# A change to a kernel

A Trainium2 kernel in raw Bass. Each change is traced through the code before it is run; then its result is given, and at the end why.

## The inputs

From the reference program:

~~~python
kernel_name = 'mk_gnn_resnorm_d1_gnn_r8_74b01e'
_drawn_inputs = setup_inputs
def setup_inputs(seed: int=0):
    np.random.seed(seed)
    _w = jnp.asarray
    def _rec_inputs():
        import jax
        import jax.numpy as jnp
        _gk = jax.random.key(seed)
        x = -8.776e-05 + 1 * jax.random.normal(jax.random.fold_in(_gk, 1), (6250, 256), jnp.float32)
        src = jax.random.randint(jax.random.fold_in(_gk, 2), (100000,), 0, 6250, jnp.int32)
        dst = jax.random.randint(jax.random.fold_in(_gk, 3), (100000,), 0, 6250, jnp.int32)
        _o = jnp.argsort(dst, stable=True)
        src = src[_o]
        dst = dst[_o]
        edge_type_16 = jax.random.randint(jax.random.fold_in(_gk, 12), (100000,), 0, 16, jnp.int32)
        edge_weight1 = jax.random.uniform(jax.random.fold_in(_gk, 13), (100000, 1), jnp.float32, 0.0, 0.999998)
        return (x, src, dst, edge_type_16, edge_weight1)
    x, src, dst, edge_type_16, edge_weight1 = _rec_inputs()
    def _L0_gnn_setup():
        import jax, jax.numpy as jnp
        import numpy as np
        N_NODES = 2500
        N_EDGES = 40000
        NUM_RELS = 16
        IN_FEAT = 256
        OUT_FEAT = 256
        key = jax.random.key(seed)
        k_h, k_w, k_n, k_s, k_d, k_r = jax.random.split(key, 6)
        h = jax.random.normal(k_h, (N_NODES, IN_FEAT), dtype=jnp.float32)
        weight = jax.random.normal(k_w, (NUM_RELS, IN_FEAT, OUT_FEAT), dtype=jnp.float32)
        norm = jax.random.uniform(k_n, (N_EDGES, 1), dtype=jnp.float32)
        src = jax.random.randint(k_s, (N_EDGES,), 0, N_NODES, dtype=jnp.int32)
        dst = jax.random.randint(k_d, (N_EDGES,), 0, N_NODES, dtype=jnp.int32)
        rel_type = jax.random.randint(k_r, (N_EDGES,), 0, NUM_RELS, dtype=jnp.int32)
        return {'h': h, 'weight': weight, 'norm': norm, 'src': src, 'dst': dst, 'rel_type': rel_type}
    _L0_gnn_all = _L0_gnn_setup()
    _L0_gnn_in = {k: v for k, v in _L0_gnn_all.items() if k in ('weight',)}
    del _L0_gnn_all
    return {'x': x, 'src': src, 'dst': dst, 'edge_type_16': edge_type_16, 'edge_weight1': edge_weight1, 'L0_gnn_weight': _L0_gnn_in['weight']}
def setup_inputs(seed=0):
    import zlib
    import numpy as np
    out = dict(_drawn_inputs(seed))
    spreads = {}
    factors = {}
    for name, (base, spread) in spreads.items():
        noise = np.random.default_rng([zlib.crc32(name.encode()), seed]).standard_normal(out[name].shape)
        drawn = base * np.exp(spread * noise) if base else spread * noise
        out[name] = jnp.asarray(drawn.astype(out[name].dtype))
    for name, factor in factors.items():
        out[name] = (out[name] * factor).astype(out[name].dtype)
    return out
~~~

## The kernel

This version passes the check below. Parts that the changes do not touch are left out, as marked.

~~~python
import concourse.bass as bass
from concourse import mybir
from contextlib import ExitStack
P = 128
EPS = 1e-5
BLOCK = 14
SEG = (3, 3, 4, 4)
def after(eng, sem, value):
    if not isinstance(value, int) or value > 0:
        eng.wait_ge(sem, value)
def resnorm_gnn(nc, x_cols, weight, src_lanes, rel_lanes, dst_lanes, norm_lanes,
                dst_blocks, out):
    f32, f32r, i32, bf16 = mybir.dt.float32, mybir.dt.float32r, mybir.dt.int32, mybir.dt.bfloat16
    ALU, ACT, AX = mybir.AluOpType, mybir.ActivationFunctionType, mybir.AxisListType
    NODES, F = out.shape
    RELS = 2 * weight.shape[0]
    TILES = x_cols.shape[1] // P
    HALVES = F // P
    PAIRS = RELS // 2
    STAGES = len(SEG)
    STAGE_RELS = RELS // STAGES
    STAGE_PAIRS = PAIRS // STAGES
    STAGE_ROWS = TILES * P * STAGE_RELS
    REL_BITS = STAGE_RELS.bit_length() - 1
    CHUNKS = src_lanes.shape[1]
    BLOCKS = CHUNKS // BLOCK
    SEG_START = [sum(SEG[:s]) for s in range(STAGES + 1)]
    GMAX = max(SEG)
    GROUPS = STAGES * BLOCKS
    RING = 4
# ... lines 31 to 37 stand in the diff
    SORT_BATCHES = BLOCKS // BATCH_BLOCKS
    VCOLS = VALUES * BLOCK
    SLICE = 8
    SCOLS = SLICE * STAGES * BLOCK
    BATCH = 4
    BATCHES = TILES // BATCH
# ... lines 44 to 50 stand in the diff
    first_dram = nc.dram_tensor("first_dram", [BLOCKS, 1], i32).ap()
# ... lines 52 to 68 stand in the diff
            return ctx.enter_context(nc.sbuf_tensor(name, shape, dt))
        def sem(name):
            return ctx.enter_context(nc.semaphore(name))
        w_split = sb("w_split", [P, 2, PAIRS, HALVES, 2 * F], f32r)
        stage = sb("stage", [P, XRING, TROW], f32)
        x_raw = sb("x_raw", [P, XRING, HALVES, P], f32)
        x_split = sb("x_split", [P, XRING, 2, HALVES, P], f32r)
        rows = sb("rows", [P, RING * GMAX, F], f32)
        w_raw = rows[:, :, :].rearrange("p (a s) (h n) -> p a (s h n)", a=4, h=2)
        W_RING = 4
        val = rows[:, :, :].rearrange("p s f -> p (s f)").bitcast(bf16)[:, 0:CHUNKS * VALUES].rearrange(
            "p (b v c) -> p b v c", v=VALUES, c=BLOCK)
        msg = sb("msg", [P, 2, 2, GMAX, F], f32r)
        onehot = sb("onehot", [P, 2, GMAX, P], f32r)
        acc = sb("acc", [P, HALVES, (TILES + 1) * P], f32)
        PAD = RING * GMAX
        row_s = sb("row_s", [P, CHUNKS + PAD], i32)
        norm_s = sb("norm_s", [P, CHUNKS + PAD], f32)
        off_s = sb("off_s", [P, CHUNKS + PAD], f32)
# ... lines 88 to 92 left out
        window_base = sb("window_base", [P, TILES], f32)
        ident = sb("ident", [P, P], f32)
        first_all = sb("first_all", [P, BLOCKS], i32)
        span = sb("span", [BLOCKS, 3], i32)
        further_col = sb("further_col", [BLOCKS, 1], i32)
# ... lines 98 to 116 left out
        def part(k, dt=f32, n=1):
# ... lines 118 to 126 left out
        lane_each = part(2, bf16, 2)[:, 0:P * BLOCK].rearrange("p (n c) -> p n c", c=BLOCK)
        slot_each = part(2, bf16, 2)[:, P * BLOCK:(P + BLOCK) * BLOCK].rearrange("p (s c) -> p s c", c=BLOCK)
        moved = part(4, n=VALUES).rearrange("p (b v c) -> p b v c", v=VALUES, c=BLOCK)
        high_f, packed_i, mlow_i, mdst_f, mnorm_f = part(11), part(12, i32), part(13, i32), part(14), part(15)
        dst_g = flat[0:BLOCKS, 13 * CHUNKS:13 * CHUNKS + BLOCK * P].bitcast(i32)
        hot = lane_hot[:, :, :, :].rearrange("p a n c -> p (a n c)")[:, 0:BLOCKS * STAGES * BLOCK].rearrange(
            "p (b q c) -> p b q c", q=STAGES, c=BLOCK)
# ... lines 134 to 139 left out
        psum = ctx.enter_context(nc.psum_tensor("psum", [P, 8, 2 * F], f32))
        bank = [psum[:, k, :] for k in range(8)]
        SUM_BANKS = 4
        w_in = [sem(f"w_in{k}") for k in range(W_RING)]
        x_in = [sem(f"x_in{b}") for b in range(XRING)]
        stored = [sem(f"stored{b}") for b in range(XRING)]
        gathered = [sem(f"gathered{b}") for b in range(RING * GMAX)]
        w_hi_done, w_lo_done = sem("w_hi_done"), sem("w_lo_done")
        x_hi_done, x_lo_done = sem("x_hi_done"), sem("x_lo_done")
# ... lines 149 to 155 stand in the diff
        placed_done, permuted, moved_done, sorted_done = sem("placed_done"), sem("permuted"), sem("moved_done"), sem("sorted_done")
        row_now_done, norm_now_done, off_now_done = sem("row_now_done"), sem("norm_now_done"), sem("off_now_done")
        pool_passed = sem("pool_passed")
        hi_done, lo_done = sem("hi_done"), sem("lo_done")
        dst_rel_done = sem("dst_rel_done")
        onehot_first, onehot_more = sem("onehot_first"), sem("onehot_more")
        sum_first, sum_more = sem("sum_first"), sem("sum_more")
        all_added, acc_done, turned = sem("all_added"), sem("acc_done"), sem("turned")
        stats_done, aggr_done, std_done, rstd_done = sem("stats_done"), sem("aggr_done"), sem("std_done"), sem("rstd_done")
        shift_done, stats_seen = sem("shift_done"), sem("stats_seen")
        norm_dve, norm_act = sem("norm_dve"), sem("norm_act")
        out_done = [sem("out_done0"), sem("out_done1")]
        block = ctx.enter_context(nc.Block())
        def col(t, i, n=1):
            return t[:, bass.ds(i, n)]
        def chunk(s, beta, j=0):
            return BLOCKS * SEG_START[s] + SEG[s] * beta + j
        def gather_uses(s, u, it, j):
            per_round = ROUND_GROUPS // RING
            return sum(ROUNDS * per_round for n in SEG[:s] if n > j) + per_round * it + u // RING
        @block.sync
# ... lines 177 to 203 stand in the diff
                    sp.wait_ge(w_lo_done, k - W_RING + 1)
# ... lines 205 to 211 stand in the diff
            sp.wait_ge(span_out, 32)
            sp.dma_start(first_all[:, :], first_dram.rearrange("g a -> a g").to_broadcast([P, BLOCKS])).then_inc(ranges_in, 16)
# ... lines 214 to 230 stand in the diff
                sp.dma_start(out[bass.ds(q * BATCH * P, BATCH * P), :].rearrange("(t p) f -> p t f", p=P),
                             out_sb[:, b * BATCH:(b + 1) * BATCH, :]).then_inc(out_done[b], 16)
            with sp.Fori(0, BATCHES // 2) as i:
                store_out(2 * i, 0)
                store_out(2 * i + 1, 1)
            sp.wait_ge(norm_dve, (BATCH // 2) * BATCHES + 1)
            sp.dma_start(out[(TILES - 1) * P:NODES, :], out_sb[0:LAST, 0, :]).then_inc(out_done[0], 16)
            sp.wait_ge(out_done[0], 16 * (BATCHES // 2 + 1))
            sp.wait_ge(out_done[1], 16 * (BATCHES // 2))
        @block.gpsimd
        def _(pool):
# ... lines 242 to 249 left out
            for s in range(STAGES):
                pool.memset(need[:, s:s + 1], float(SEG_START[s + 1] * P if s + 1 < STAGES else 0)).then_inc(consts, 1)
            pool.iota(slot_b[:, :], pattern=[[1, BLOCK]], base=0, channel_multiplier=0,
# ... lines 253 to 257 left out
            pool.iota(window_base[:, :], pattern=[[P, TILES]], base=0, channel_multiplier=0,
                      allow_small_or_imprecise_dtypes=True).then_inc(consts, 1)
            pool.memset(eps[:, :], EPS).then_inc(consts, 1)
            pool.memset(row_s[:, CHUNKS:], 0).then_inc(consts, 1)
            pool.memset(norm_s[:, CHUNKS:], 0.0).then_inc(consts, 1)
            pool.memset(off_s[:, CHUNKS:], 0.0).then_inc(consts, 1)
            def split_rest(m, b):
                pool.wait_ge(x_hi_done, m + 1)
# ... lines 266 to 285 stand in the diff
            def gather(s, it, u, stages):
                beta = ROUND_GROUPS * it + u
                after(pool, lo_done, BLOCKS * s + beta - RING + 1)
                pool.wait_ge(row_now_done, BLOCKS * s + beta + 1)
                pool.sem_inc(pool_passed, 1)
                for j in range(SEG[s]):
                    k = (u % RING) * GMAX + j
                    pool.indirect_dma_start(
                        out=rows[:, k, :], out_offset=None, in_=table[0:stages * STAGE_ROWS, :],
                        in_offset=bass.IndirectOffsetOnAxis(ap=row_now[:, u * GMAX + j:u * GMAX + j + 1], axis=0),
# ... lines 296 to 298 left out
            def segment(s, stages):
                wait_tables(stages - 1)
                if s == 0:
                    for u in range(ROUND_GROUPS):
                        gather(s, 0, u, stages)
                with pool.Fori(1 if s == 0 else 0, ROUNDS) as it:
                    for u in range(ROUND_GROUPS):
# ... lines 306 to 314 left out
        def _(act):
            for dst_t, src_t in ((rel_i, rel_lanes), (src_i, src_lanes), (dst_i, dst_lanes), (norm_f, norm_lanes)):
                act.dma_start(dst_t, src_t[:, :]).then_inc(edges_in, 16)
            act.dma_start(dst_g, dst_blocks[:, :]).then_inc(dst_g_in, 16)
            def split_leading(m, b, used):
                act.wait_ge(x_in[b], 16 * (used + 1))
# ... lines 321 to 345 stand in the diff
                nc.scalar.activation(moved[:, bass.ds(q * BATCH_BLOCKS, BATCH_BLOCKS)].rearrange("p b v c -> p (b v c)"),
                                     bank[SUM_BANKS + b][:, 0:BATCH_BLOCKS * VCOLS], ACT.Copy).then_inc(moved_done, 1)
            with act.Fori(0, 7) as it:
                for half in range(2):
                    transform(1, it, 2 * half)
                    transform(1, it, 2 * half + 1)
                    keep_moved(2 * it + half, half)
            def name_rows(c, r):
                act.copy(row_now[:, r * GMAX:(r + 1) * GMAX], col(row_s, c, GMAX)).then_inc(row_now_done, 1)
                act.copy(norm_now[:, r * GMAX:(r + 1) * GMAX], col(norm_s, c, GMAX)).then_inc(norm_now_done, 1)
                act.copy(off_now[:, r * GMAX:(r + 1) * GMAX], col(off_s, c, GMAX)).then_inc(off_now_done, 1)
            def scale(s, it, u):
                beta = ROUND_GROUPS * it + u
                g = BLOCKS * s + beta
                act.wait_ge(norm_now_done, g + 1)
                act.wait_ge(onehot_first, g + 1)
                for j in range(SEG[s]):
                    k = (u % RING) * GMAX + j
                    act.wait_ge(gathered[k], 16 * (gather_uses(s, u, it, j) + 1))
                    nc.scalar.activation(msg[:, u % 2, 0, j, :], rows[:, k, :], ACT.Copy,
                                         scale=norm_now[:, u * GMAX + j:u * GMAX + j + 1]).then_inc(hi_done, 1)
                if isinstance(beta, int) and beta + RING >= BLOCKS and s + 1 < STAGES:
                    c = chunk(s + 1, beta + RING - BLOCKS)
# ... lines 369 to 397 stand in the diff
                for s in range(STAGES - 1):
                    segment(s, True)
            segment(STAGES - 1, False)
            def normalise(q, b, uses, tiles):
# ... lines 402 to 409 left out
                for t in range(1, BATCH, 2):
                    nc.scalar.activation(out_sb[:, b * BATCH + t, :], bank[b * BATCH + t][:, 0:F], ACT.Identity,
# ... lines 412 to 414 left out
            with act.Fori(1, BATCHES // 2) as i:
# ... lines 416 to 418 left out
        @block.vector
        def _(dve):
            chain = [0]
            def link(instruction):
# ... lines 423 to 430 stand in the diff
                dve.wait_ge(w_hi_done, k + 1)
                nc.vector.tensor_tensor(w_split[:, 1, k].rearrange("p h n -> p (h n)"), w_raw[:, k % W_RING],
                                        w_split[:, 0, k].rearrange("p h n -> p (h n)").bitcast(f32),
                                        ALU.subtract).then_inc(w_lo_done, 1)
            def blocks(t):
                return t.rearrange("p (b c) -> p b c", c=BLOCK)
# ... lines 437 to 440 left out
            link(V.memset(goes_on, 1.0))
            V.memset(goes_on.rearrange("p (b n) -> p b n", n=STAGES * BLOCK)[:, :, 0:1], 0.0)
            link(V.tensor_single_scalar(key_i, rel_i, REL_BITS, ALU.arith_shift_right))
            key_blocks = key_i.rearrange("p (b c) -> p b c", c=BLOCK)
            for q in range(STAGES):
                V.tensor_single_scalar(hot[:, :, q, :], key_blocks, float(q), ALU.is_equal).then_inc(hot_done, 1)
# ... lines 447 to 452 left out
            V.tensor_single_scalar(further_col[:, :], span[:, 2:3], P.bit_length() - 1,
                                   ALU.arith_shift_right).then_inc(span_done, 1)
            link(V.tensor_single_scalar(low_i, rel_i, STAGE_RELS - 1, ALU.bitwise_and))
            link(V.scalar_tensor_tensor(out=srow_i, in0=src_i, scalar=float(STAGE_RELS), in1=low_i,
                                        op0=ALU.mult, op1=ALU.add))
            link(V.scalar_tensor_tensor(out=row_i, in0=key_i, scalar=float(STAGE_ROWS), in1=srow_i,
                                        op0=ALU.mult, op1=ALU.add))
            link(V.tensor_single_scalar(dlow_i, dst_i, P - 1, ALU.bitwise_and))
            link(V.tensor_single_scalar(dhi_i, dst_i, P.bit_length() - 1, ALU.arith_shift_right))
# ... lines 462 to 473 left out
            for i in range(BLOCKS // SLICE):
# ... lines 475 to 482 left out
                link(V.tensor_reduce(pos_f[:, i * SLICE * BLOCK:(i + 1) * SLICE * BLOCK].rearrange("p (b c) -> p b c", c=BLOCK),
                                     ranks.rearrange("p (b q c) -> p b c q", q=STAGES, c=BLOCK), AX.X, ALU.add))
                dve.sem_inc(ranked_done, 1)
            link(V.tensor_reduce(least[:, :], cum[:, :, :].rearrange("p b q -> p q b"), AX.X, ALU.min))
            link(V.tensor_tensor(short[:, :], least[:, :], need[:, :], ALU.is_lt))
            V.tensor_reduce(late[:, :], short[:, :], AX.X, ALU.max).then_inc(late_done, 1)
            link(V.tensor_copy(pos_i, pos_f))
            link(V.tensor_single_scalar(plane_i, pos_i, P - 1, ALU.bitwise_and))
            link(V.tensor_single_scalar(pslot_i, pos_i, P.bit_length() - 1, ALU.arith_shift_right))
            V.tensor_copy(lane_each, lane_b[:, :].rearrange("p (n a) -> p n a", a=1).to_broadcast([P, P, BLOCK]))
            V.tensor_copy(slot_each, slot_b[:, :].rearrange("p (n a) -> p n a", a=1).to_broadcast([P, BLOCK, BLOCK]))
            link(V.tensor_copy(plane_b, plane_i))
            link(V.tensor_copy(pslot_b, pslot_i))
            def place_batch(q):
                after(dve, placed_done, BATCH_BLOCKS * q)
                V.tensor_tensor(slot_hot, col(pslot_b, q * BATCH_BLOCKS * BLOCK, BATCH_BLOCKS * BLOCK).rearrange(
                                    "p (e a c) -> p e a c", a=1, c=BLOCK).to_broadcast([P, BATCH_BLOCKS, BLOCK, BLOCK]),
                                slot_each.rearrange("p (a s) c -> p a s c", a=1).to_broadcast(
                                    [P, BATCH_BLOCKS, BLOCK, BLOCK]),
                                ALU.is_equal).then_inc(slots_done, 1)
                for e in range(BATCH_BLOCKS):
                    n = BATCH_BLOCKS * q + e
                    after(dve, permuted, n - 1)
                    V.tensor_tensor(lane_hot[:, e % 2], col(plane_b, n * BLOCK, BLOCK).rearrange(
                                        "p (a c) -> p a c", a=1).to_broadcast([P, P, BLOCK]),
                                    lane_each, ALU.is_equal).then_inc(lanes_done, 1)
                    dve.wait_ge(slots_done, q + 1)
                    V.tensor_tensor(placed[:, e % 2],
                                    slot_hot[:, e:e + 1].to_broadcast([P, VALUES, BLOCK, BLOCK]),
                                    val[:, bass.ds(n, 1)].rearrange("p b v c -> p (b v) c").rearrange(
                                        "p v (a c) -> p v a c", a=1).to_broadcast([P, VALUES, BLOCK, BLOCK]),
                                    ALU.mult).then_inc(placed_done, 1)
# ... lines 515 to 542 stand in the diff
                V.tensor_tensor(onehot[:, b, 0:n, :],
                                lane[:, :].rearrange("p (a n) -> p a n", a=1).to_broadcast([P, n, P]),
                                offsets.rearrange("p (g a) -> p g a", a=1).to_broadcast([P, n, P]),
                                ALU.is_equal).then_inc(opened, 1)
            def add_window(node, b):
                place = acc[:, :, bass.ds(node, P)]
                V.tensor_tensor(place, place, psum[:, SUM_BANKS + HALVES * b:SUM_BANKS + HALVES * (b + 1), 0:P],
                                ALU.add).then_inc(acc_done, 1)
            def open_group(g, slot, n):
                dve.wait_ge(off_now_done, g + 1)
                lane_is(off_now[:, slot * GMAX:slot * GMAX + n], slot % 2, n, onehot_first)
            def split_group(s, it, u):
                beta = ROUND_GROUPS * it + u
                for j in range(SEG[s]):
                    dve.wait_ge(hi_done, chunk(s, beta, j + 1))
                    k = (u % RING) * GMAX + j
                    split = V.scalar_tensor_tensor(out=msg[:, u % 2, 1, j, :], in0=rows[:, k, :],
                                                   scalar=norm_now[:, u * GMAX + j:u * GMAX + j + 1],
                                                   in1=msg[:, u % 2, 0, j, :].bitcast(f32),
                                                   op0=ALU.mult, op1=ALU.subtract)
                split.then_inc(lo_done, 1)
            def find_group(g):
                node = dve.value_load(first[0:1, bass.ds(g, 1)], min_val=0, max_val=NODES - 1)
                windows = dve.value_load(further[0:1, bass.ds(g, 1)], min_val=0, max_val=TILES - 1)
                return node, windows, dve.snap(more) + g
            def finish_group(g, slot, node, windows, added):
                b = slot % 2
                dve.wait_ge(sum_first, g + 1)
                if not isinstance(g, int) or g > 0:
                    dve.wait_ge(acc_done, added)
                add_window(node, b)
                with dve.If(windows > 0):
                    with dve.Fori(1, windows + 1) as w:
                        V.tensor_scalar(dst_rel[:, :], off_now[:, slot * GMAX:(slot + 1) * GMAX], col(window_base, w),
# ... lines 577 to 584 left out
            def group(s, it, u):
                g = BLOCKS * s + ROUND_GROUPS * it + u
                begins = isinstance(g, int) and g == 0
                if not begins:
                    place = find_group(g - 1)
                split_group(s, it, u)
                if not begins:
                    finish_group(g - 1, (u - 1) % NAMED, *place)
# ... lines 593 to 618 stand in the diff
                for s in range(STAGES - 1):
                    segment(s, True)
            segment(STAGES - 1, False)
            finish_group(GROUPS - 1, NAMED - 1, *find_group(GROUPS - 1))
            dve.wait_ge(acc_done, dve.snap(more) + GROUPS)
            dve.sem_inc(all_added, 1)
            def normalise(q, b, uses, tiles):
                for t in range(tiles):
                    dve.wait_ge(turned, q * BATCH + t + 1)
                    nc.vector.bn_stats(stats[:, b, t, :], bank[b * BATCH + t][:, 0:F]).then_inc(stats_done, 1)
                dve.wait_ge(stats_done, q * BATCH + tiles)
                dve.sem_inc(stats_seen, 1)
# ... lines 631 to 635 left out
                nc.vector.scalar_tensor_tensor(out=shift[:, b, 0:tiles], in0=mean_var[:, b, 0:tiles, 0], scalar=-1.0,
                                               in1=rstd[:, b, 0:tiles], op0=ALU.mult, op1=ALU.mult).then_inc(shift_done, 1)
                if uses is not None:
                    dve.wait_ge(out_done[b], 16 * uses)
                for t in range(0, tiles, 2):
                    nc.vector.tensor_scalar(out_sb[:, b * BATCH + t, :], bank[b * BATCH + t][:, 0:F],
                                            mean_var[:, b, t, 0:1], rstd[:, b, t:t + 1],
                                            ALU.subtract, ALU.mult).then_inc(norm_dve, 1)
            normalise(0, 0, None, BATCH)
            normalise(1, 1, None, BATCH)
            with dve.Fori(1, BATCHES // 2) as i:
                normalise(2 * i, 0, i, BATCH)
                normalise(2 * i + 1, 1, i, BATCH)
# ... lines 649 to 670 stand in the diff
                b = SUM_BANKS + 2 * (i % 2)
                after(pe, ranked_done, i - 1)
                slice_hot = hot[:, i * SLICE:(i + 1) * SLICE].rearrange("p b q c -> p (b q c)")
# ... lines 674 to 682 stand in the diff
                for e in range(BATCH_BLOCKS):
                    pe.wait_ge(placed_done, BATCH_BLOCKS * q + e + 1)
                    for c in range(BLOCK):
                        last = nc.tensor.matmul(bank[SUM_BANKS + b][:, e * VCOLS:(e + 1) * VCOLS],
                                                lane_hot[:, e % 2, :, c],
                                                placed[:, e % 2, :, :, c].rearrange("p v s -> p (v s)"),
                                                start=c == 0, stop=c == BLOCK - 1, skip_group_check=True)
                    last.then_inc(permuted, 1)
            def sort_round(it):
                for half in range(2):
                    permute(2 * it + half, half)
# ... lines 694 to 701 stand in the diff
                for j in range(n):
                    for h in range(HALVES):
                        for a in range(2):
                            last = nc.tensor.matmul(psum[:, SUM_BANKS + HALVES * b + h, 0:P],
# ... lines 706 to 708 left out
                last.then_inc(done, 1)
            def group(s, it, u):
                g = BLOCKS * s + ROUND_GROUPS * it + u
                windows = pe.value_load(further[0:1, bass.ds(g, 1)], min_val=0, max_val=TILES - 1)
                pe.wait_ge(lo_done, g + 1)
                sum_group(u % 2, SEG[s], sum_first)
                with pe.If(windows > 0):
                    with pe.Fori(1, windows + 1):
                        pe.reg_add(more, more, 1)
                        pe.wait_ge(onehot_more, pe.snap(more))
                        sum_group(u % 2, SEG[s], sum_more)
            pe.wait_ge(moved_done, SORT_BATCHES)
            pe.wait_ge(ranges_in, 16 * (1 + 2 * STAGES))
# ... lines 722 to 737 stand in the diff
                for s in range(STAGES - 1):
                    segment(s, True)
            segment(STAGES - 1, False)
            def turn(q, b, tiles, first):
                for t in range(tiles):
                    if not first:
                        pe.wait_ge(norm_act if t % 2 else norm_dve, (BATCH // 2) * (q - 2) + t // 2 + 1)
                    for h in range(HALVES):
                        last = nc.tensor.transpose(bank[b * BATCH + t][:, h * P:(h + 1) * P],
                                                   acc[:, h, bass.ds((q * BATCH + t) * P, P)], ident[:, :])
                    last.then_inc(turned, 1)
# ... lines 749 to 753 left out
def kernel(x, src, dst, edge_type_16, edge_weight1, L0_gnn_weight):
# ... lines 755 to 762 left out
    chunks = -(-edges // (P * BLOCK)) * BLOCK
# ... lines 764 to 787 left out
~~~

## The check

Each version is built for the chip and then run in the instruction-level simulator with its race detector on. The run must end, and the outputs must be finite and agree with the reference within bounds. A version can fail by a data race, a semaphore race, a deadlock, NaN or inf, wrong values, a read of memory that it has not written, or a refusal by the build. The simulator fills memory that was never written with NaN and refuses most reads of bytes that still belong to an earlier tile.

## Change 1, to the kernel above

~~~diff
--- before.py
+++ after.py
@@ -31,7 +31,6 @@
     NAMED = 2 * RING
     ROUNDS = 7
     ROUND_GROUPS = BLOCKS // ROUNDS
-    ROUND_TILES = TILES // ROUNDS
     XRING = 4
     VALUES = 7
     BATCH_BLOCKS = 4
@@ -44,7 +43,7 @@
     TROW = STAGE_RELS * F
     LAST = NODES - (TILES - 1) * P
     CONSTS = 10 + STAGES
-    assert TILES == ROUNDS * ROUND_TILES and BLOCKS == ROUNDS * ROUND_GROUPS == SLICE * ROUNDS
+    assert BLOCKS == ROUNDS * ROUND_GROUPS == SLICE * ROUNDS
     assert ROUND_GROUPS == NAMED
     assert TILES % (2 * BATCH) == 1 and RELS * TILES * P * P < 1 << 24 and SEG_START[-1] == BLOCK
     table = nc.dram_tensor("table", [STAGES * STAGE_ROWS, F], f32).ap()
@@ -52,17 +51,45 @@
     further_dram = nc.dram_tensor("further_dram", [BLOCKS, 1], i32).ap()
     table_tiles = table.rearrange("(t p r) f -> t p (r f)", p=P, r=STAGE_RELS)
     xc = x_cols.rearrange("(h p) n -> p h n", p=P)
-    ROUND_SETS = [(3, 7), (7, 4)] + [(7, 7)] * (STAGES - 1)
-    def slot_uses(length, slot):
-        return len(range(slot, length, XRING))
+    PARTS = [(0, 3, 7), (0, 7, 4), (1, 1, 8),
+             (1, 5, 8), (1, 1, 1), (2, 1, 7),
+             (2, 5, 8), (2, 1, 2), (3, 1, 6),
+             (3, 5, 8), (3, 1, 3)]
+    STEPS = STAGES * TILES
+    assert [sum(n * k for q, n, k in PARTS if q == s) for s in range(STAGES)] == [TILES] * STAGES
+    PARTS.append((STAGES, 1, 1))
+    LEAD = 2
+    LOOP = [3, 6, 9]
+    LAST_ROUND = [[(p, 0, u) for p in parts for u in range(PARTS[p][2])] for parts in ((4, 5), (7, 8), (10,))]
+    def beside_groups(s, it):
+        if not isinstance(it, int) or it < ROUNDS - 2:
+            return [(LOOP[s], it, u) for u in range(PARTS[LOOP[s]][2])]
+        return LAST_ROUND[s] if it == ROUNDS - 2 else []
+    SLOT_START = [0] + [sum(n * k for _, n, k in PARTS[1:p]) % XRING for p in range(1, len(PARTS))]
+    def slot(part, u):
+        return (SLOT_START[part] + u) % XRING
+    def slot_next(part, u):
+        return (u + 1) % PARTS[0][2] % XRING if part == 0 else slot(part, u + 1)
+    def slot_uses(part, b):
+        return len(range((b - SLOT_START[part]) % XRING, PARTS[part][2], XRING))
     def step(part, it, u):
-        length = ROUND_SETS[part][1]
-        before = sum(n * k for n, k in ROUND_SETS[:part])
-        used = sum(n * slot_uses(k, u % XRING) for n, k in ROUND_SETS[:part])
-        return before + length * it + u, used + slot_uses(length, u % XRING) * it + u // XRING
-    STAGE_END_USES = [[sum(n * slot_uses(k, b) for n, k in ROUND_SETS[:s + 2]) for b in range(XRING)]
+        b = slot(part, u)
+        before = sum(n * k for _, n, k in PARTS[:part])
+        used = sum(PARTS[p][1] * slot_uses(p, b) for p in range(part))
+        return before + PARTS[part][2] * it + u, used + slot_uses(part, b) * it + u // XRING
+    def advance(part, it, u, by):
+        u += by
+        while u >= PARTS[part][2]:
+            u -= PARTS[part][2]
+            if not isinstance(it, int) or it + 1 < PARTS[part][1]:
+                it = it + 1
+            elif part + 1 < len(PARTS):
+                part, it = part + 1, 0
+            else:
+                return None
+        return part, it, u
+    STAGE_END_USES = [[sum(n * slot_uses(p, b) for p, (q, n, _) in enumerate(PARTS) if q <= s) for b in range(XRING)]
                       for s in range(STAGES)]
-    STEPS = STAGES * TILES
     ctx = ExitStack()
     with ctx:
         def sb(name, shape, dt):
@@ -149,7 +176,7 @@
         bank_done, evac_done = sem("bank_done"), sem("evac_done")
         edges_in, dst_g_in, acc_in = sem("edges_in"), sem("dst_g_in"), sem("acc_in")
         made, consts, span_done, span_out, ranges_in = sem("made"), sem("consts"), sem("span_done"), sem("span_out"), sem("ranges_in")
-        acc_tail, sort_steps = sem("acc_tail"), sem("sort_steps")
+        sort_steps = sem("sort_steps")
         hot_done, totals_done, late_done = sem("hot_done"), sem("totals_done"), sem("late_done")
         ranked_done = sem("ranked_done")
         slots_done, lanes_done = sem("slots_done"), sem("lanes_done")
@@ -177,27 +204,30 @@
         def _(sp):
             def load_x(part, it, u):
                 m, _ = step(part, it, u)
-                tile = m % TILES if isinstance(m, int) else m - max(part - 1, 0) * TILES
-                sp.dma_start(x_raw[:, u % XRING], xc[:, :, bass.ds(tile * P, P)]).then_inc(x_in[u % XRING], 16)
+                b = slot(part, u)
+                tile = m % TILES if isinstance(m, int) else m - PARTS[part][0] * TILES
+                sp.dma_start(x_raw[:, b], xc[:, :, bass.ds(tile * P, P)]).then_inc(x_in[b], 16)
             def next_use(part, it, u):
-                rounds, length = ROUND_SETS[part]
-                if u + XRING < length:
-                    return part, it, u + XRING
-                if isinstance(it, int) and it + 1 == rounds:
-                    return (part + 1, 0, u % XRING) if part + 1 < len(ROUND_SETS) else None
-                return part, it + 1, u % XRING
-            def run(part, it, s):
-                for u in range(ROUND_SETS[part][1]):
+                distance = XRING
+                if part == 0 and u + XRING >= PARTS[0][2]:
+                    distance = PARTS[0][2] - u + u % XRING
+                return advance(part, it, u, distance)
+            def run(part, it):
+                for u in range(PARTS[part][2]):
                     m, _ = step(part, it, u)
                     after(sp, x_lo_done, m + 1)
                     use = next_use(part, it, u)
                     if use is not None:
                         load_x(*use)
-                    elif u % XRING == 0:
-                        sp.dma_start(x_raw[:, 0], xc[:, :, 0:P]).then_inc(x_in[0], 16)
                     after(sp, evac_done, STAGE_PAIRS * (m + 1))
                     sp.dma_start(table_tiles[bass.ds(m, 1)].rearrange("a p n -> (a p) n"),
-                                 stage[:, u % XRING]).then_inc(stored[u % XRING], 16)
+                                 stage[:, slot(part, u)]).then_inc(stored[slot(part, u)], 16)
+            def run_part(part):
+                rounds = PARTS[part][1]
+                if rounds > 1:
+                    with sp.Fori(0, rounds - 1) as it:
+                        run(part, it)
+                run(part, rounds - 1)
             load_x(0, 0, 0)
             for k in range(PAIRS):
                 if k >= W_RING:
@@ -205,7 +235,7 @@
                 sp.dma_start(w_raw[:, k % W_RING], weight[k]).then_inc(w_in[k % W_RING], 16)
                 if 0 < k < XRING:
                     load_x(0, 0, k)
-            run(0, 0, 0)
+            run(0, 0)
             sp.wait_ge(span_done, 4)
             sp.dma_start(first_dram[:, :], span[:, 0:1]).then_inc(span_out, 16)
             sp.dma_start(further_dram[:, :], further_col[:, :]).then_inc(span_out, 16)
@@ -214,17 +244,13 @@
             for s in range(STAGES):
                 sp.dma_start(first[:, s * BLOCKS:(s + 1) * BLOCKS], first_dram.rearrange("g a -> a g")).then_inc(ranges_in, 16)
                 sp.dma_start(further[:, s * BLOCKS:(s + 1) * BLOCKS], further_dram.rearrange("g a -> a g")).then_inc(ranges_in, 16)
-            run(0, 1, 0)
-            run(0, 2, 0)
-            with sp.Fori(0, 6) as it:
-                run(1, it, 0)
-            run(1, 6, 0)
-            sp.wait_ge(sorted_done, 1)
+            run(0, 1)
+            run(0, 2)
+            run_part(1)
+            sp.wait_ge(sorted_done, 2)
             sp.dma_start(acc[:, :, 0:TILES * P], xc).then_inc(acc_in, 16)
-            for s in range(1, STAGES):
-                with sp.Fori(0, 6) as it:
-                    run(s + 1, it, s)
-                run(s + 1, 6, s)
+            for part in range(LEAD, len(PARTS) - 1):
+                run_part(part)
             def store_out(q, b):
                 sp.wait_ge(norm_dve, (BATCH // 2) * (q + 1))
                 sp.wait_ge(norm_act, (BATCH // 2) * (q + 1))
@@ -266,20 +292,17 @@
                 pool.tensor_tensor(x_split[:, b, 1], x_raw[:, b], x_split[:, b, 0].bitcast(f32),
                                    ALU.subtract).then_inc(x_lo_done, 1)
             split_rest(0, 0)
-            for part, rounds in ((0, 3), (1, 7)):
-                length = ROUND_SETS[part][1]
+            for part in range(LEAD + 1):
                 def run(it):
-                    for u in range(length):
+                    for u in range(PARTS[part][2]):
                         m, _ = step(part, it, u)
-                        split_rest(m + 1, (u + 1) % length % XRING)
-                if part == 0:
-                    for it in range(rounds):
+                        split_rest(m + 1, slot_next(part, u))
+                if part == 1:
+                    with pool.Fori(0, PARTS[1][1]) as it:
                         run(it)
                 else:
-                    with pool.Fori(0, rounds) as it:
+                    for it in range(PARTS[part][1]):
                         run(it)
-            pool.wait_ge(sorted_done, 1)
-            pool.memset(acc[:, :, TILES * P:], 0.0).then_inc(acc_tail, 1)
             def wait_tables(s):
                 for b in range(XRING):
                     pool.wait_ge(stored[b], 16 * STAGE_END_USES[s][b])
@@ -321,25 +344,27 @@
                 after(act, bank_done, STAGE_PAIRS * (m - 2))
                 nc.scalar.activation(x_split[:, b, 0], x_raw[:, b], ACT.Copy).then_inc(x_hi_done, 1)
             def transform(part, it, u):
-                length = ROUND_SETS[part][1]
                 m, used = step(part, it, u)
-                if u + 1 < length:
+                if PARTS[part][1] == 1 and u + 1 == PARTS[part][2]:
+                    m_next, used_next = step(part + 1, 0, 0)
+                elif u + 1 < PARTS[part][2]:
                     m_next, used_next = step(part, it, u + 1)
                 else:
                     m_next, used_next = step(part, it + 1, 0)
-                split_leading(m_next, (u + 1) % length % XRING, used_next)
-                after(act, stored[u % XRING], 16 * used)
+                split_leading(m_next, slot_next(part, u), used_next)
+                b = slot(part, u)
+                after(act, stored[b], 16 * used)
                 for k in range(STAGE_PAIRS):
                     act.wait_ge(bank_done, STAGE_PAIRS * m + k + 1)
-                    nc.scalar.activation(stage[:, u % XRING, k * 2 * F:(k + 1) * 2 * F],
-                                         bank[(u % 2) * STAGE_PAIRS + k], ACT.Copy).then_inc(evac_done, 1)
+                    nc.scalar.activation(stage[:, b, k * 2 * F:(k + 1) * 2 * F],
+                                         bank[(b % 2) * STAGE_PAIRS + k], ACT.Copy).then_inc(evac_done, 1)
             split_leading(0, 0, 0)
             for k in range(PAIRS):
                 act.wait_ge(w_in[k % W_RING], 16 * (k // W_RING + 1))
                 nc.scalar.activation(w_split[:, 0, k].rearrange("p h n -> p (h n)"), w_raw[:, k % W_RING],
                                      ACT.Copy).then_inc(w_hi_done, 1)
-            for it in range(3):
-                for u in range(ROUND_TILES):
+            for it in range(PARTS[0][1]):
+                for u in range(PARTS[0][2]):
                     transform(0, it, u)
             def keep_moved(q, b):
                 act.wait_ge(permuted, BATCH_BLOCKS * (q + 1))
@@ -369,29 +394,36 @@
                 else:
                     c = chunk(s, beta + RING)
                 name_rows(c, (u + RING) % NAMED)
-            act.wait_ge(sorted_done, 1)
-            for g in range(RING):
-                name_rows(chunk(0, g), g)
+            for u in range(PARTS[LEAD][2]):
+                if u == 6:
+                    act.wait_ge(sorted_done, 1)
+                    for g in range(RING):
+                        name_rows(chunk(0, g), g)
+                transform(LEAD, 0, u)
             act.wait_ge(late_done, 1)
             is_late = act.value_load(late[0:1, 0:1], min_val=0, max_val=1)
             def segment(s, beside):
                 def run(it):
+                    steps = beside_groups(s, it) if beside else []
                     for u in range(ROUND_GROUPS):
                         scale(s, it, u)
-                        if beside and u < ROUND_TILES:
-                            transform(s + 2, it, u)
+                        if u < len(steps):
+                            transform(*steps[u])
                 if s == 0:
                     run(0)
-                apart = SEG[s] != SEG[min(s + 1, STAGES - 1)]
-                with act.Fori(1 if s == 0 else 0, ROUNDS - apart) as it:
+                with act.Fori(1 if s == 0 else 0, ROUNDS - 2) as it:
                     run(it)
-                if apart:
-                    run(ROUNDS - 1)
+                run(ROUNDS - 2)
+                run(ROUNDS - 1)
             with act.If(is_late > 0):
-                for s in range(1, STAGES):
-                    with act.Fori(0, ROUNDS) as it:
-                        for u in range(ROUND_TILES):
-                            transform(s + 1, it, u)
+                for part in range(LEAD + 1, len(PARTS) - 1):
+                    if PARTS[part][1] > 1:
+                        with act.Fori(0, PARTS[part][1]) as it:
+                            for u in range(PARTS[part][2]):
+                                transform(part, it, u)
+                    else:
+                        for u in range(PARTS[part][2]):
+                            transform(part, 0, u)
                 for s in range(STAGES - 1):
                     segment(s, False)
             with act.If(is_late < 1):
@@ -423,8 +455,10 @@
                 chain[0] += 1
                 instruction.then_inc(sort_steps, 1)
                 dve.wait_ge(sort_steps, chain[0])
-            def split_rest(m, b):
-                dve.wait_ge(x_hi_done, m + 1)
+            def next_rest(part, it, u):
+                m, _ = step(part, it, u)
+                b = slot_next(part, u)
+                dve.wait_ge(x_hi_done, m + 2)
                 nc.vector.tensor_tensor(x_split[:, b, 1], x_raw[:, b], x_split[:, b, 0].bitcast(f32),
                                         ALU.subtract).then_inc(x_lo_done, 1)
             for k in range(PAIRS):
@@ -515,28 +549,33 @@
             place_batch(0)
             with dve.Fori(1, SORT_BATCHES) as q:
                 place_batch(q)
-            def by_segment(s, t):
-                return t.rearrange("p (b c) -> p b c", c=BLOCK)[:, :, SEG_START[s]:SEG_START[s + 1]]
-            def summing(s, t):
-                return t[:, BLOCKS * SEG_START[s]:BLOCKS * SEG_START[s + 1]].rearrange("p (b c) -> p b c", c=SEG[s])
             dve.wait_ge(moved_done, SORT_BATCHES)
-            link(V.scalar_tensor_tensor(out=blocks(high_f), in0=moved[:, :, 2, :], scalar=256.0, in1=moved[:, :, 1, :],
-                                        op0=ALU.mult, op1=ALU.add))
-            link(V.scalar_tensor_tensor(out=blocks(packed_i), in0=blocks(high_f), scalar=256.0, in1=moved[:, :, 0, :],
-                                        op0=ALU.mult, op1=ALU.add))
-            link(V.tensor_single_scalar(mlow_i, packed_i, P - 1, ALU.bitwise_and))
-            link(V.scalar_tensor_tensor(out=blocks(mdst_f), in0=moved[:, :, 3, :], scalar=float(P), in1=blocks(mlow_i),
-                                        op0=ALU.mult, op1=ALU.add))
-            link(V.tensor_tensor(blocks(mnorm_f), moved[:, :, 4, :], moved[:, :, 5, :], ALU.add))
             dve.wait_ge(ranges_in, 16 * (1 + 2 * STAGES))
-            for s in range(STAGES):
-                V.tensor_single_scalar(summing(s, row_s), by_segment(s, packed_i), P.bit_length() - 1, ALU.arith_shift_right)
-                V.tensor_tensor(summing(s, norm_s), by_segment(s, mnorm_f),
-                                moved[:, :, 6, SEG_START[s]:SEG_START[s + 1]], ALU.add)
-                link(V.tensor_tensor(summing(s, off_s), by_segment(s, mdst_f),
+            def unpack(s):
+                def seg(t):
+                    return t.rearrange("p (b c) -> p b c", c=BLOCK)[:, :, SEG_START[s]:SEG_START[s + 1]]
+                def summing(t):
+                    return t[:, BLOCKS * SEG_START[s]:BLOCKS * SEG_START[s + 1]].rearrange("p (b c) -> p b c", c=SEG[s])
+                part_of = [moved[:, :, v, SEG_START[s]:SEG_START[s + 1]] for v in range(VALUES)]
+                V.tensor_tensor(seg(mnorm_f), part_of[4], part_of[5], ALU.add)
+                link(V.scalar_tensor_tensor(out=seg(high_f), in0=part_of[2], scalar=256.0, in1=part_of[1],
+                                            op0=ALU.mult, op1=ALU.add))
+                V.tensor_tensor(summing(norm_s), seg(mnorm_f), part_of[6], ALU.add)
+                link(V.scalar_tensor_tensor(out=seg(packed_i), in0=seg(high_f), scalar=256.0, in1=part_of[0],
+                                            op0=ALU.mult, op1=ALU.add))
+                V.tensor_single_scalar(summing(row_s), seg(packed_i), P.bit_length() - 1, ALU.arith_shift_right)
+                link(V.tensor_single_scalar(seg(mlow_i), seg(packed_i), P - 1, ALU.bitwise_and))
+                link(V.scalar_tensor_tensor(out=seg(mdst_f), in0=part_of[3], scalar=float(P), in1=seg(mlow_i),
+                                            op0=ALU.mult, op1=ALU.add))
+                link(V.tensor_tensor(summing(off_s), seg(mdst_f),
                                      first_all[:, :].rearrange("p (g a) -> p g a", a=1).to_broadcast([P, BLOCKS, SEG[s]]),
                                      ALU.subtract))
+            unpack(0)
             dve.sem_inc(sorted_done, 1)
+            for s in range(1, STAGES):
+                unpack(s)
+            dve.sem_inc(sorted_done, 1)
+            link(V.memset(acc[:, :, TILES * P:], 0.0))
             more = dve.alloc_register("dve_more")
             dve.reg_mov(more, 0)
             def lane_is(offsets, b, n, opened):
@@ -593,26 +632,30 @@
                 n = max(SEG[s], SEG[min(s + 1, STAGES - 1)]) if u == ROUND_GROUPS - 1 else SEG[s]
                 open_group(g + 1, (u + 1) % NAMED, n)
             dve.wait_ge(acc_in, 16)
-            dve.wait_ge(acc_tail, 1)
             is_late = dve.value_load(late[0:1, 0:1], min_val=0, max_val=1)
             open_group(0, 0, SEG[0])
             def segment(s, beside):
                 def run(it):
+                    steps = beside_groups(s, it) if beside else []
                     for u in range(ROUND_GROUPS):
                         group(s, it, u)
-                        if beside and u < ROUND_TILES:
-                            m, _ = step(s + 2, it, u)
-                            split_rest(m + 1, (u + 1) % ROUND_TILES % XRING)
+                        if u < len(steps):
+                            next_rest(*steps[u])
                 if s == 0:
                     run(0)
-                with dve.Fori(1 if s == 0 else 0, ROUNDS) as it:
+                with dve.Fori(1 if s == 0 else 0, ROUNDS - 2) as it:
                     run(it)
+                run(ROUNDS - 2)
+                run(ROUNDS - 1)
             with dve.If(is_late > 0):
-                for s in range(1, STAGES):
-                    with dve.Fori(0, ROUNDS) as it:
-                        for u in range(ROUND_TILES):
-                            m, _ = step(s + 1, it, u)
-                            split_rest(m + 1, (u + 1) % ROUND_TILES % XRING)
+                for part in range(LEAD + 1, len(PARTS) - 1):
+                    if PARTS[part][1] > 1:
+                        with dve.Fori(0, PARTS[part][1]) as it:
+                            for u in range(PARTS[part][2]):
+                                next_rest(part, it, u)
+                    else:
+                        for u in range(PARTS[part][2]):
+                            next_rest(part, 0, u)
                 for s in range(STAGES - 1):
                     segment(s, False)
             with dve.If(is_late < 1):
@@ -649,22 +692,23 @@
             normalise(BATCHES, 0, BATCHES // 2, 1)
         @block.tensor
         def _(pe):
-            PARTS = ((0, 0), (0, 1), (1, 0))
+            PRODUCTS = ((0, 0), (0, 1), (1, 0))
             def transform(part, it, u):
-                s = max(part - 1, 0)
+                s, b = PARTS[part][0], slot(part, u)
                 m, _ = step(part, it, u)
                 pe.wait_ge(x_lo_done, m + 1)
+                back = 1 if u == 0 and part <= 1 and isinstance(it, int) else 2
                 for k in range(STAGE_PAIRS):
                     pair = STAGE_PAIRS * s + k
                     if part == 0 and it == 0 or (u == 0 and k == 0):
                         pe.wait_ge(w_lo_done, pair + 1)
-                    after(pe, evac_done, STAGE_PAIRS * (m - (1 if u == 0 else 2)) + k + 1)
-                    steps = [(a, c, h) for a, c in PARTS for h in range(HALVES)]
+                    after(pe, evac_done, STAGE_PAIRS * (m - back) + k + 1)
+                    steps = [(a, c, h) for a, c in PRODUCTS for h in range(HALVES)]
                     for n, (a, c, h) in enumerate(steps):
-                        last = nc.tensor.matmul(bank[(u % 2) * STAGE_PAIRS + k], x_split[:, u % XRING, a, h],
+                        last = nc.tensor.matmul(bank[(b % 2) * STAGE_PAIRS + k], x_split[:, b, a, h],
                                                 w_split[:, c, pair, h], start=n == 0, stop=n == len(steps) - 1)
                     last.then_inc(bank_done, 1)
-            for u in range(ROUND_TILES):
+            for u in range(PARTS[0][2]):
                 transform(0, 0, u)
             pe.wait_ge(hot_done, STAGES)
             for i in range(BLOCKS // SLICE):
@@ -674,9 +718,9 @@
                 nc.tensor.matmul(bank[b][:, 0:SCOLS], ones_b[:, :], slice_hot, start=True, stop=True)
                 nc.tensor.matmul(bank[b + 1][:, 0:SCOLS], later_b[:, :], slice_hot,
                                  start=True, stop=True).then_inc(totals_done, 1)
-                if i < ROUND_TILES:
+                if i < PARTS[0][2]:
                     transform(0, 1, i)
-            for u in range(ROUND_TILES):
+            for u in range(PARTS[0][2]):
                 transform(0, 2, u)
             def permute(q, b):
                 after(pe, moved_done, q - 1)
@@ -694,8 +738,10 @@
                     transform(1, it, 2 * half)
                     transform(1, it, 2 * half + 1)
             sort_round(0)
-            with pe.Fori(1, 7) as it:
+            with pe.Fori(1, PARTS[1][1]) as it:
                 sort_round(it)
+            for u in range(PARTS[LEAD][2]):
+                transform(LEAD, 0, u)
             more = pe.alloc_register("pe_more")
             pe.reg_mov(more, 0)
             def sum_group(b, n, done):
@@ -722,16 +768,25 @@
             pe.wait_ge(late_done, 1)
             is_late = pe.value_load(late[0:1, 0:1], min_val=0, max_val=1)
             def segment(s, beside):
-                with pe.Fori(0, ROUNDS) as it:
+                def run(it):
+                    steps = beside_groups(s, it) if beside else []
                     for u in range(ROUND_GROUPS):
-                        if beside and u < ROUND_TILES:
-                            transform(s + 2, it, u)
+                        if u < len(steps):
+                            transform(*steps[u])
                         group(s, it, u)
+                with pe.Fori(0, ROUNDS - 2) as it:
+                    run(it)
+                run(ROUNDS - 2)
+                run(ROUNDS - 1)
             with pe.If(is_late > 0):
-                for s in range(1, STAGES):
-                    with pe.Fori(0, ROUNDS) as it:
-                        for u in range(ROUND_TILES):
-                            transform(s + 1, it, u)
+                for part in range(LEAD + 1, len(PARTS) - 1):
+                    if PARTS[part][1] > 1:
+                        with pe.Fori(0, PARTS[part][1]) as it:
+                            for u in range(PARTS[part][2]):
+                                transform(part, it, u)
+                    else:
+                        for u in range(PARTS[part][2]):
+                            transform(part, 0, u)
                 for s in range(STAGES - 1):
                     segment(s, False)
             with pe.If(is_late < 1):
~~~

### Trace

1. The diff, hunk by hunk.
- Constants: `ROUND_TILES` goes; `PARTS`, `SLOT_START`, `slot`, `advance` and `beside_groups` replace `ROUND_SETS`.
- Semaphores: `acc_tail` goes.
- Sync: loads and stores go by `slot(part, u)`; the acc load waits `sorted_done` 2.
- GpSimd: splits parts 0 to 2; its acc-tail memset and `sorted_done` wait go.
- Scalar: `transform` uses the new slots; part 2 runs before the segments, with `name_rows` at u = 6; segments peel rounds 5 and 6.
- Vector: `next_rest` replaces `split_rest`; `unpack(s)` works per segment; the acc-tail memset arrives.
- Tensor: banks go by `b % 2`, and `back` is new.

2. Sizes. 100000 edges give CHUNKS = 784 and BLOCKS = 56; TILES = 49, ROUND_GROUPS = 8, STAGE_PAIRS = 2. Stage sums are 21+28, 8+40+1, 7+40+2 and 6+40+3, each 49, so the assertion holds before `PARTS.append((STAGES, 1, 1))`. `SLOT_START` is 0,0,0,0,0,1,0,0,2,0,0,3.

3. Do slots join at part ends? `slot_next(0, 6)` is 7 % 7 % 4 = 0, the slot that part 1 and each later part-0 round start on. `slot_next(4, 0)` = 1 = start of part 5; `slot_next(5, 6)` = 0; `slot_next(7, 1)` = 2; `slot_next(8, 5)` = 0; `slot_next(10, 2)` = 3 = start of part 11. From m = 21 on, the slot is (m − 21) % 4. Looping parts 1, 3, 6 and 9 have lengths 4 or 8, so `step(part, it + 1, 0)` at their end gives the next part's m and use count. These joins agree.

4. Does every split get its load? In part 0, u = 3 advances 7 (slot 3 of the next round), and u = 4, 5, 6 advance 3 to slots 0, 1, 2. From part 3, it = 4, u = 5, `advance` steps through part 4 to (5, 0, 0), slot 1. From part 9's last u = 7, m = 192, it reaches (11, 0, 0): m = 196, tile 196 % 49 = 0, slot 3. That is what `split_leading(196, 3, ...)` awaits. Part 10 then yields None for all three. The old extra load of slot 0 is replaced correctly.

5. PSUM banks 0 to 3. m = 20 sits in slot 2 and m = 21 in slot 0, both parity 0. `back` is 1 there because `sort_round(0)` passes an integer, so m = 21 waits `evac_done` 2·20 + k + 1. Elsewhere parity alternates and `back` = 2 covers the previous user; m = 98 (slot 1) after m = 97 (slot 0) fits. Reuse of `x_split` waits `bank_done` 2·(m − 2), so m − 3 is done; the closest reuse, m = 7 after m = 4, is exactly that distance.

6. Could the lead part deadlock? Sync finishes part 1 with m = 52 loaded, then waits `sorted_done` 2. Scalar can go on until m = 52, whose `split_leading(53)` needs a load after that wait. Vector reaches both increments from `moved_done` 14 and `ranges_in`, which Scalar and Sync produced earlier. Vector then awaits `acc_in` and `off_now_done`; the latter comes from `name_rows` at u = 6. No cycle forms.

7. `sorted_done` 1 covers only `unpack(0)`. The four `name_rows(chunk(0, g), g)` read columns up to 9 + 4 = 13, inside segment 0's 168. Does a later read run over? beta = 55 reads columns 165 to 168, and 168 belongs to `unpack(1)`. `scale` awaits `onehot_first` before such naming, and Vector increments that only after all unpacking. The overrun is ordered.

8. Inside `unpack`, `mnorm_f` is written unlinked, then the linked `high_f` write waits before `norm_s` reads it. Vector is strict FIFO, by the Trainium skill's PSUM page, so the later completion covers it. `packed_i`, `mlow_i` and `mdst_f` each pass through a link. The slices are all [P, 56, n].

9. The memset of `acc[:, :, TILES * P:]` covers flat columns 6272–6399 and 12672–12799. If `part(k)` is a CHUNKS-wide piece of this buffer (the lines are left out), the first range is piece 8, inside `moved`. The memset follows all four unpacks and their links; the acc DMA writes a disjoint range. Its own link precedes `add_window`. Removing Pool's memset therefore leaves no unwritten tail.

10. What else did `acc_tail` order? `x_lo_done` has two incrementers: Pool for m = 0 to 57, Vector from m = 58. Formerly Vector's wait on `acc_tail` followed Pool's last split. Could Vector's first increment now precede Pool's 58th? `next_rest(3, 0, 0)` awaits `x_hi_done` 59, which Scalar's `split_leading(58)` gives after `bank_done` 112 and after `transform(2, 0, 7)`, which needs only m = 56. That alone does not imply Pool's split of m = 57.

11. On the not-late path, however, `group(0, 0, 0)` comes first on Vector and waits `hi_done`, which comes from `scale(0, 0, 0)`, which waits `gathered`. That gather is issued on Pool after `split_rest(57, 0)`, and the Trainium skill calls GpSimd's queue strict FIFO, with SWDGE descriptors generated on its cores. Vector's increment thus follows Pool's in queue order, though the GPSIMD page warns that consecutive Pool instructions are no barrier between cores. On the late path no gather intervenes and the order would be open. That path needs a block short of its count: 384 against a mean near 448 with deviation about 18, roughly 3.5 deviations over 56 blocks, so it is unlikely to run.

12. Table readiness. Stage 1 ends at m = 97, run in segment 0 round 5; stage 2 at m = 146 in segment 1 round 5; stage 3 at m = 195 in segment 2 round 5. All precede the segment that gathers them, and `STAGE_END_USES` counts q <= s. Scalar, Vector and Tensor all use `beside_groups` with the same peeled rounds, so their step sequences agree. No gather waits on a later transform.

13. Weighing. Slots, loads, banks, tables and the unpack order close. The riskiest access is the handover of `x_lo_done` from Pool to Vector without `acc_tail`; on the executed path the gather behind `pool.indirect_dma_start` closes it by queue order, which leaves some risk of a reported semaphore race. A pass is the likelier forecast.

Verdict before the run: it passes the check (chance of passing: 66 in 100).

### Result

The version failed with a semaphore race.

~~~text
SemaphoreRace: DVE (I-14405) increments semaphore 131:x_lo_done from 58 to 59 and is not ordered after SP (I-35722)'s wait for it >= 58, which can be met by Pool (I-1097) (incremented it to 58) and also by this update: on hardware the wait may pass after either.
~~~

## Trying a fix

Steps 10 and 11 found it. Pool's 58th increment of `x_lo_done` meets SP's wait for 58 at m = 57; DVE's raises 58 to 59. The removed `acc_tail` wait ordered these increments; queue order through the gather does not. Vector must wait for all 58 itself, on either path.

~~~diff
--- before.py
+++ after.py
@@ -633,4 +633,5 @@
                 open_group(g + 1, (u + 1) % NAMED, n)
             dve.wait_ge(acc_in, 16)
+            dve.wait_ge(x_lo_done, sum(n * k for _, n, k in PARTS[:LEAD + 1]) + 1)
             is_late = dve.value_load(late[0:1, 0:1], min_val=0, max_val=1)
             open_group(0, 0, SEG[0])
~~~

The count is 21 + 28 + 8 + 1 = 58, exactly Pool's splits, so every later Vector increment follows them on both paths. Pool's last split needs Scalar's `split_leading(57)` and SP's load of m = 57. Those need `sorted_done` 2 but nothing Vector does after this wait, so no cycle forms. The remaining risk is a second fault hidden behind the first, in the new slots or the peeled rounds. Chance of passing: 87 in 100.

The patched version passed the check.

The run confirms that one wait for 58 closes the reported pair and that no second fault shows under the check; the patched version was not run on a chip. The patch cures the fault. Vector's `open_group(0, 0, SEG[0])` and first group now also follow Pool's last split. Vector's own wait for 58 is one order that suffices, not the only one: the removed `acc_tail` wait gave another. The memset stays on Vector. Which branch brought the message, no run separated.

## Why change 1 failed

An increment that a wait did not count is safe if it is ordered after that wait, or after the increments that the wait counted. This is the rule for a wait for at least a count, and the message applies it.

Before the change, Pool's memset of the `acc` tail followed its last split, and its completion released Vector through `acc_tail`. After it, Vector's first increment is ordered after neither. Its wait for `x_hi_done` 59 rests on SP's load of m = 58, which SP issues at m = 54, before its wait at m = 57, and on no completion of Pool's split of m = 57.

Chip harm is unclear. On the late path an early count could release Tensor onto a stale low half, and let SP reload `x_raw` too soon. On the other path the gather chain likely delays Vector, but that is no completion guarantee.

The trace in hindsight. Step 10 found the pair and asked the right question; step 11 closed it wrongly. It took "queue order" from `split_rest(57, 0)` to the gather as completion, while itself quoting the warning that consecutive Pool instructions are no barrier. The Trainium skill's GPSIMD page says completion gates what waits on an instruction's semaphore, and does not hold back the next Pool instruction. None of the gather's printed waits covers m = 57: `lo_done`, `row_now_done`, and the table stores, which end at m = 48 if the left-out call passes `stages` = 1.

Step 11 also admitted that the late path was open, then set it aside as unlikely. That branch is in the built program, and the estimate ignored padding: 56 blocks of 1792 lanes hold 352 more lanes than edges, and how these are keyed is not printed. It also tested only 384, while `need` holds 384, 768 and 1280. Which branch the message came from is not shown.

Step 5 has a harmless slip: parity also repeats at m = 7 and m = 14, the starts of part 0's later rounds, and there too `back` is 1.

Step 13 repeats the closure. It names the right access as the riskiest and still forecasts a pass; the patched version passes once Vector waits for Pool's full count.

To carry over. When a change removes a wait while one semaphore passes from one producing engine to another, check that each increment of the second producer is still ordered after the waits that do not count it, or after the completed increments that those waits count. A wait on the first producer's full count gives that, and so does another semaphore chain that follows its completion. Issue order alone behind a Pool instruction does not; a wait on the completion of a later Pool compute instruction, as with the removed `acc_tail` memset, does.
